# Per-pass DRAM copies of the scan's B and C rows, with the stores, broadcast loads and completion counts that go with them

A Trainium2 kernel in raw Bass, reviewed for correctness before it was run.

## The reference

~~~python
import numpy as np
import jax
import jax.numpy as jnp
def _softmax(x, axis=-1):
    return jax.nn.softmax(x, axis=axis)
def _gelu(x):
    return jax.nn.gelu(x, approximate=True)
def _silu(x):
    return jax.nn.silu(x)
def _sigmoid(x):
    return jax.nn.sigmoid(x)
def _layernorm(x, axis=-1, eps=1e-05):
    m = jnp.mean(x, axis=axis, keepdims=True)
    v = jnp.var(x, axis=axis, keepdims=True)
    return (x - m) / jnp.sqrt(v + eps)
def _scatter_add(tgt, idx, src, axis=0):
    return tgt.at[idx].add(src)
def _segment_sum(src, seg, n):
    return jax.ops.segment_sum(src, seg, n)
kernel_name = 'mk_adaln_d1_jaxref_r4_d02860'
def setup_inputs(seed: int=0):
    np.random.seed(seed)
    _w = jnp.asarray
    def _L0_attn_setup():
        import jax, jax.numpy as jnp
        import numpy as np
        D_MODEL = 256
        N_HEADS = 16
        D_FF = 1024
        D_STATE = 16
        D_CONV = 4
        EXPAND = 2
        D_INNER = D_MODEL * EXPAND
        DT_RANK = D_MODEL // 16
        BATCH = 4
        SEQ = 256
        def _ln(x, w, b):
            m = jnp.mean(x, axis=-1, keepdims=True)
            v = jnp.var(x, axis=-1, keepdims=True)
            return (x - m) / jnp.sqrt(v + 1e-05) * w + b
        key = jax.random.key(seed)
        ks = jax.random.split(key, 32)
        s = 0.02
        inp = {}
        inp['x'] = jax.random.normal(ks[0], (BATCH, SEQ, D_MODEL), jnp.float32)
        inp['ln1_w'] = jnp.ones((D_MODEL,), jnp.float32)
        inp['ln1_b'] = jnp.zeros((D_MODEL,), jnp.float32)
        inp['ln2_w'] = jnp.ones((D_MODEL,), jnp.float32)
        inp['ln2_b'] = jnp.zeros((D_MODEL,), jnp.float32)
        inp['q_w'] = jax.random.normal(ks[1], (D_MODEL, D_MODEL), jnp.float32) * s
        inp['q_b'] = jnp.zeros((D_MODEL,), jnp.float32)
        inp['k_w'] = jax.random.normal(ks[2], (D_MODEL, D_MODEL), jnp.float32) * s
        inp['k_b'] = jnp.zeros((D_MODEL,), jnp.float32)
        inp['v_w'] = jax.random.normal(ks[3], (D_MODEL, D_MODEL), jnp.float32) * s
        inp['v_b'] = jnp.zeros((D_MODEL,), jnp.float32)
        inp['o_w'] = jax.random.normal(ks[4], (D_MODEL, D_MODEL), jnp.float32) * s
        inp['o_b'] = jnp.zeros((D_MODEL,), jnp.float32)
        inp['in_proj_w'] = jax.random.normal(ks[5], (D_MODEL, 2 * D_INNER), jnp.float32) * s
        inp['conv_w'] = jax.random.normal(ks[6], (D_INNER, D_CONV), jnp.float32) * 0.2
        inp['conv_b'] = jnp.zeros((D_INNER,), jnp.float32)
        inp['x_proj_w'] = jax.random.normal(ks[7], (D_INNER, DT_RANK + 2 * D_STATE), jnp.float32) * s
        dt_std = DT_RANK ** (-0.5)
        inp['dt_w'] = jax.random.uniform(ks[8], (DT_RANK, D_INNER), jnp.float32, -dt_std, dt_std)
        dt = jnp.exp(jax.random.uniform(ks[9], (D_INNER,), jnp.float32) * (np.log(0.1) - np.log(0.001)) + np.log(0.001))
        inp['dt_b'] = dt + jnp.log(-jnp.expm1(-dt))
        A = jnp.tile(jnp.arange(1, D_STATE + 1, dtype=jnp.float32), (D_INNER, 1))
        inp['A_log'] = jnp.log(A)
        inp['D_param'] = jnp.ones((D_INNER,), jnp.float32)
        inp['ssm_out_w'] = jax.random.normal(ks[10], (D_INNER, D_MODEL), jnp.float32) * s
        inp['mix_weight'] = jnp.full((D_MODEL,), 0.5, jnp.float32)
        inp['ffn_w1'] = jax.random.normal(ks[11], (D_MODEL, D_FF), jnp.float32) * s
        inp['ffn_b1'] = jnp.zeros((D_FF,), jnp.float32)
        inp['ffn_w2'] = jax.random.normal(ks[12], (D_FF, D_MODEL), jnp.float32) * s
        inp['ffn_b2'] = jnp.zeros((D_MODEL,), jnp.float32)
        return inp
    _L0_attn_in = _L0_attn_setup()
    def _L0_ffn_setup():
        import jax, jax.numpy as jnp
        import numpy as np
        B, S, D, O, E, R, TOP_K = (4, 256, 256, 256, 8, 16, 2)
        SCALING = 32.0 / 16.0
        NEG_INF = -1000000000.0
        key = jax.random.key(seed)
        ks = jax.random.split(key, 6)
        return {'x': jax.random.normal(ks[0], (B, S, D), jnp.float32), 'base_w': jax.random.normal(ks[1], (O, D), jnp.float32) * 0.02, 'base_b': jnp.zeros((O,), jnp.float32), 'lora_A': jax.random.normal(ks[2], (E, D, R), jnp.float32) * 0.02, 'lora_B': jax.random.normal(ks[3], (E, R, O), jnp.float32) * 0.02, 'router_w': jax.random.normal(ks[4], (E, D), jnp.float32) * 0.02, 'router_b': jnp.zeros((E,), jnp.float32)}
    _L0_ffn_in = _L0_ffn_setup()
    _L0_c = _w((lambda *s: np.random.randn(*s).astype(np.float32) * 0.05)(32, 256))
    _L0_wmod = _w((lambda *s: np.random.randn(*s).astype(np.float32) * 0.05)(256, 6 * 256) * 256 ** (-0.5))
    _d = {'L0_attn_x': _L0_attn_in['x'], 'L0_attn_ln1_w': _L0_attn_in['ln1_w'], 'L0_attn_ln1_b': _L0_attn_in['ln1_b'], 'L0_attn_ln2_w': _L0_attn_in['ln2_w'], 'L0_attn_ln2_b': _L0_attn_in['ln2_b'], 'L0_attn_q_w': _L0_attn_in['q_w'], 'L0_attn_q_b': _L0_attn_in['q_b'], 'L0_attn_k_w': _L0_attn_in['k_w'], 'L0_attn_k_b': _L0_attn_in['k_b'], 'L0_attn_v_w': _L0_attn_in['v_w'], 'L0_attn_v_b': _L0_attn_in['v_b'], 'L0_attn_o_w': _L0_attn_in['o_w'], 'L0_attn_o_b': _L0_attn_in['o_b'], 'L0_attn_in_proj_w': _L0_attn_in['in_proj_w'], 'L0_attn_conv_w': _L0_attn_in['conv_w'], 'L0_attn_conv_b': _L0_attn_in['conv_b'], 'L0_attn_x_proj_w': _L0_attn_in['x_proj_w'], 'L0_attn_dt_w': _L0_attn_in['dt_w'], 'L0_attn_dt_b': _L0_attn_in['dt_b'], 'L0_attn_A_log': _L0_attn_in['A_log'], 'L0_attn_D_param': _L0_attn_in['D_param'], 'L0_attn_ssm_out_w': _L0_attn_in['ssm_out_w'], 'L0_attn_mix_weight': _L0_attn_in['mix_weight'], 'L0_attn_ffn_w1': _L0_attn_in['ffn_w1'], 'L0_attn_ffn_b1': _L0_attn_in['ffn_b1'], 'L0_attn_ffn_w2': _L0_attn_in['ffn_w2'], 'L0_attn_ffn_b2': _L0_attn_in['ffn_b2'], 'L0_ffn_base_w': _L0_ffn_in['base_w'], 'L0_ffn_base_b': _L0_ffn_in['base_b'], 'L0_ffn_lora_A': _L0_ffn_in['lora_A'], 'L0_ffn_lora_B': _L0_ffn_in['lora_B'], 'L0_ffn_router_w': _L0_ffn_in['router_w'], 'L0_ffn_router_b': _L0_ffn_in['router_b'], 'L0_c': _L0_c, 'L0_wmod': _L0_wmod}
    _x0 = _d['L0_attn_x']
    _d['L0_attn_x'] = jax.random.normal(jax.random.fold_in(jax.random.key(seed), 1), (32, 512, 256), dtype=_x0.dtype)
    del _x0
    return _d
def reference(L0_attn_x, L0_attn_ln1_w, L0_attn_ln1_b, L0_attn_ln2_w, L0_attn_ln2_b, L0_attn_q_w, L0_attn_q_b, L0_attn_k_w, L0_attn_k_b, L0_attn_v_w, L0_attn_v_b, L0_attn_o_w, L0_attn_o_b, L0_attn_in_proj_w, L0_attn_conv_w, L0_attn_conv_b, L0_attn_x_proj_w, L0_attn_dt_w, L0_attn_dt_b, L0_attn_A_log, L0_attn_D_param, L0_attn_ssm_out_w, L0_attn_mix_weight, L0_attn_ffn_w1, L0_attn_ffn_b1, L0_attn_ffn_w2, L0_attn_ffn_b2, L0_ffn_base_w, L0_ffn_base_b, L0_ffn_lora_A, L0_ffn_lora_B, L0_ffn_router_w, L0_ffn_router_b, L0_c, L0_wmod):
    def _L0_attn_ref(x, ln1_w, ln1_b, ln2_w, ln2_b, q_w, q_b, k_w, k_b, v_w, v_b, o_w, o_b, in_proj_w, conv_w, conv_b, x_proj_w, dt_w, dt_b, A_log, D_param, ssm_out_w, mix_weight, ffn_w1, ffn_b1, ffn_w2, ffn_b2):
        import jax, jax.numpy as jnp
        import numpy as np
        D_MODEL = 256
        N_HEADS = 16
        D_FF = 1024
        D_STATE = 16
        D_CONV = 4
        EXPAND = 2
        D_INNER = D_MODEL * EXPAND
        DT_RANK = D_MODEL // 16
        BATCH = 4
        SEQ = 256
        def _ln(x, w, b):
            m = jnp.mean(x, axis=-1, keepdims=True)
            v = jnp.var(x, axis=-1, keepdims=True)
            return (x - m) / jnp.sqrt(v + 1e-05) * w + b
        B, L, Dm = x.shape
        H = N_HEADS
        hd = Dm // H
        xn = _ln(x, ln1_w, ln1_b)
        q = (xn @ q_w + q_b).reshape(B, L, H, hd)
        k = (xn @ k_w + k_b).reshape(B, L, H, hd)
        v = (xn @ v_w + v_b).reshape(B, L, H, hd)
        scores = jnp.einsum('bqhd,bkhd->bhqk', q, k) * hd ** (-0.5)
        causal = jnp.tril(jnp.ones((L, L), bool))
        scores = jnp.where(causal[None, None], scores, -jnp.inf)
        attn = jax.nn.softmax(scores, axis=-1)
        attn_out = jnp.einsum('bhqk,bkhd->bqhd', attn, v).reshape(B, L, Dm) @ o_w + o_b
        xz = xn @ in_proj_w
        Di = xz.shape[-1] // 2
        x_ssm, z = (xz[..., :Di], xz[..., Di:])
        K = conv_w.shape[1]
        xp = jnp.pad(x_ssm, ((0, 0), (K - 1, 0), (0, 0)))
        x_c = sum((xp[:, j:j + L, :] * conv_w[:, j] for j in range(K))) + conv_b
        x_c = jax.nn.silu(x_c)
        x_dbc = x_c @ x_proj_w
        R = dt_w.shape[0]
        N = A_log.shape[1]
        dt = jax.nn.softplus(x_dbc[..., :R] @ dt_w + dt_b)
        Bm = x_dbc[..., R:R + N]
        Cm = x_dbc[..., R + N:]
        A = -jnp.exp(A_log)
        def step(h, inp):
            xt, dtt, Bt, Ct = inp
            h = jnp.exp(dtt[..., None] * A) * h + (xt * dtt)[..., None] * Bt[:, None, :]
            y = jnp.einsum('bn,bdn->bd', Ct, h)
            return (h, y)
        h0 = jnp.zeros((B, Di, N), x.dtype)
        _, ys = jax.lax.scan(step, h0, (x_c.swapaxes(0, 1), dt.swapaxes(0, 1), Bm.swapaxes(0, 1), Cm.swapaxes(0, 1)))
        y = ys.swapaxes(0, 1)
        y = (y + x_c * D_param) * jax.nn.silu(z)
        ssm_out = y @ ssm_out_w
        alpha = jax.nn.sigmoid(mix_weight)
        x = x + alpha * attn_out + (1.0 - alpha) * ssm_out
        h2 = _ln(x, ln2_w, ln2_b)
        ffn = jax.nn.gelu(h2 @ ffn_w1 + ffn_b1, approximate=False) @ ffn_w2 + ffn_b2
        return x + ffn
    def _L0_ffn_ref(x, base_w, base_b, lora_A, lora_B, router_w, router_b):
        import jax, jax.numpy as jnp
        import numpy as np
        B, S, D, O, E, R, TOP_K = (4, 256, 256, 256, 8, 16, 2)
        SCALING = 32.0 / 16.0
        NEG_INF = -1000000000.0
        result = jnp.einsum('bsd,od->bso', x, base_w) + base_b
        ax = jnp.einsum('bsd,edr->bser', x, lora_A)
        bax = jnp.einsum('bser,ero->bseo', ax, lora_B)
        logits = jnp.einsum('bsd,ed->bse', x, router_w) + router_b
        kth = jax.lax.top_k(logits, TOP_K)[0][..., -1:]
        masked = jnp.where(logits < kth, NEG_INF, logits)
        expert_weights = jax.nn.softmax(masked, axis=-1)
        return result + SCALING * jnp.einsum('bse,bseo->bso', expert_weights, bax)
    x = L0_attn_x
    mod = (_silu(L0_c) @ L0_wmod).reshape(L0_c.shape[0], 6, 1, -1)
    sa, ca, ga, sb, cb, gb = (mod[:, 0], mod[:, 1], mod[:, 2], mod[:, 3], mod[:, 4], mod[:, 5])
    ga = (2 * (ga >= 0) - 1) * jnp.maximum(jnp.abs(ga), 0.25)
    gb = (2 * (gb >= 0) - 1) * jnp.maximum(jnp.abs(gb), 0.25)
    h = _layernorm(x, axis=-1) * (1 + ca) + sa
    x = x + ga * _L0_attn_ref(h, L0_attn_ln1_w, L0_attn_ln1_b, L0_attn_ln2_w, L0_attn_ln2_b, L0_attn_q_w, L0_attn_q_b, L0_attn_k_w, L0_attn_k_b, L0_attn_v_w, L0_attn_v_b, L0_attn_o_w, L0_attn_o_b, L0_attn_in_proj_w, L0_attn_conv_w, L0_attn_conv_b, L0_attn_x_proj_w, L0_attn_dt_w, L0_attn_dt_b, L0_attn_A_log, L0_attn_D_param, L0_attn_ssm_out_w, L0_attn_mix_weight, L0_attn_ffn_w1, L0_attn_ffn_b1, L0_attn_ffn_w2, L0_attn_ffn_b2)
    h = _layernorm(x, axis=-1) * (1 + cb) + sb
    x = x + gb * _L0_ffn_ref(h, L0_ffn_base_w, L0_ffn_base_b, L0_ffn_lora_A, L0_ffn_lora_B, L0_ffn_router_w, L0_ffn_router_b)
    return x
_drawn_inputs = setup_inputs
def setup_inputs(seed=0):
    import zlib
    import numpy as np
    out = dict(_drawn_inputs(seed))
    spreads = {'L0_attn_ln1_w': (1.0, 0.2),
     'L0_attn_ln1_b': (0.0, 0.1),
     'L0_attn_ln2_w': (1.0, 0.2),
     'L0_attn_ln2_b': (0.0, 0.1),
     'L0_attn_q_b': (0.0, 0.1),
     'L0_attn_k_b': (0.0, 0.1),
     'L0_attn_v_b': (0.0, 0.1),
     'L0_attn_o_b': (0.0, 0.1),
     'L0_attn_conv_b': (0.0, 0.1),
     'L0_attn_D_param': (1.0, 0.2),
     'L0_attn_mix_weight': (0.5, 0.2),
     'L0_attn_ffn_b1': (0.0, 0.1),
     'L0_attn_ffn_b2': (0.0, 0.1),
     'L0_ffn_base_b': (0.0, 0.1),
     'L0_ffn_router_b': (0.0, 0.1)}
    factors = {}
    for name, (base, spread) in spreads.items():
        noise = np.random.default_rng([zlib.crc32(name.encode()), seed]).standard_normal(out[name].shape)
        drawn = base * np.exp(spread * noise) if base else spread * noise
        out[name] = jnp.asarray(drawn.astype(out[name].dtype))
    for name, factor in factors.items():
        out[name] = (out[name] * factor).astype(out[name].dtype)
    return out
~~~

## The kernel before

This version passed the check below.

Parts that the change does not touch are left out, as marked.

~~~python
from contextlib import ExitStack
import concourse.bass as bass
from concourse import mybir
ALU = mybir.AluOpType
ACT = mybir.ActivationFunctionType
F32 = mybir.dt.float32
BF16 = mybir.dt.bfloat16
AX_X = mybir.AxisListType.X
B, L, D = 32, 512, 256
P = 128
TB = L // P
KT = D // P
H, HD = 16, 16
G = 4
NG = H // G
DI = 2 * D
J = DI // P
N = 16
R = 16
K_CONV = 4
FF = 4 * D
FT = FF // P
E, LR = 8, 16
EPS = 1e-5
LORA_SCALE = 2.0
SOFTPLUS_CAP = 80.0
JP = 2
UNITS = N * J // JP
SCANS = UNITS * JP
PASSES = J // JP
PASS = SCANS // PASSES
BANKS = 3
DECAYS = 3
DECAY_BANK = [e % DECAYS for e in range(SCANS)]
if DECAYS == 3:
    DECAY_BANK[-1] = 1
RING = 8
BC_SLOTS = 4
POOL_C = [e for e in range(SCANS) if e % 8 == 7]
DVE_C = [e for e in range(SCANS) if e not in POOL_C]
Q_PART = [0, 0, 1, 1, 2, 0]
K_PART = [0, 1, 0, 1, 0, 2]
TERMS = len(Q_PART)
QK_LOADS = 7
QK_SET = [0, 1, 2, 1]
QK_ROWS = TERMS * HD
MASKED = -1e30
class Signal:
    def __init__(self, sem, per):
        self.sem, self.per = sem, per
class Batch:
    def __init__(self, reg, off):
        self.reg, self.off = reg, off
    @property
    def index(self):
        return self.off if self.reg is None else self.reg * 2 + self.off
    def next(self, n=1):
        return Batch(self.reg, self.off + n)
    def at(self, signal, n=None):
        n = signal.per if n is None else n
        fixed = self.off * signal.per + n
        return fixed if self.reg is None else self.reg * (2 * signal.per) + fixed
    def wait(self, engine, signal, n=None):
        engine.wait_ge(signal.sem, self.at(signal, n))
    def wait_last(self, engine, signal, n=None):
        n = signal.per if n is None else n
        if self.reg is None and self.off == 0:
            return
        engine.wait_ge(signal.sem, self.next(-1).at(signal, n))
class Bank:
    def __init__(self):
        self.last = None
    def fill(self, pe, b, freed_by, n):
        if self.last is not None:
            before, signal, count = self.last
            before.wait(pe, signal, count)
        self.last = b, freed_by, n
    def into_loop(self, reg):
        b, signal, n = self.last
        self.last = Batch(reg, b.off), signal, n
        self.entry = b.off, signal, n
    def out_of_loop(self, turns):
        b, signal, n = self.last
        assert self.entry == (b.off - 2, signal, n)
        self.last = Batch(None, b.off + turns - 2), signal, n
def adaln_block(nc: bass.Bass, d, out):
    ctx = ExitStack()
    with ctx:
        def sb(name, shape, dt=F32):
            return ctx.enter_context(nc.sbuf_tensor(name, shape, dt))
        def pb(name):
            return ctx.enter_context(nc.psum_tensor(name, [P, 512], F32))
        def sem(name):
            return ctx.enter_context(nc.semaphore(name))
        def sig(name, per):
            return Signal(sem(name), per)
        def dram(name, shape, dt=F32):
            return nc.dram_tensor(name, shape, dt).ap()
        mod_rows = dram("mod_rows", (B, 6 * D))
        mod_cols = dram("mod_cols", (B, P, 2 * KT))
        hres_d = dram("hres_d", (B, L, D))
        qk_d = dram("qk_d", (B, 2, 3, D, L), BF16)
        bc_d = dram("bc_d", (B, 2 * N, L))
        ones_d = dram("ones_d", (2, G, L), BF16)
        w_in = sb("w_in", [P, KT, 2 * DI])
        w_qkv = sb("w_qkv", [P, 3, KT, D])
        w_o = sb("w_o", [P, KT, D])
        w_ssm = sb("w_ssm", [P, J, D])
        w_f1 = sb("w_f1", [P, KT, FF])
        w_f2 = sb("w_f2", [P, FT, D])
        w_xp = sb("w_xp", [P, J, P])
        w_dt = sb("w_dt", [P, DI])
        w_base = sb("w_base", [P, KT, D])
        w_la = sb("w_la", [P, KT, E * LR])
        w_lb = sb("w_lb", [P, D])
        w_rt = sb("w_rt", [P, KT, E])
        ident = sb("ident", [P, P])
        identb = sb("identb", [P, P], BF16)
        mask_qk = sb("mask_qk", [P, P], BF16)
        A = sb("A", [P, J, N])
        D_par = sb("D_par", [P, J])
        conv_w = sb("conv_w", [P, J, K_CONV])
        conv_b = sb("conv_b", [P, J])
        dt_b = sb("dt_b", [P, J])
        ln1 = sb("ln1", [P, 2, KT])
        ln2 = sb("ln2", [P, 2, KT])
        qkv_b = sb("qkv_b", [P, 3, KT])
        f1_b = sb("f1_b", [P, FT])
        ob_row = sb("ob_row", [P, D])
        f2b_row = sb("f2b_row", [P, D])
        bb_row = sb("bb_row", [P, D])
        rb_row = sb("rb_row", [P, E])
        eps4 = sb("eps4", [P, TB])
        mhalf4 = sb("mhalf4", [P, TB])
        scan_in = sb("scan_in", [P, 2, 2, J, L])
        dts, us = scan_in[:, :, 0], scan_in[:, :, 1]
        xc = sb("xc", [P, J, L])
        zs = sb("zs", [P, TB, DI])
        state = sb("state", [P, RING, L])
        bc = sb("bc", [P, BC_SLOTS, 2, L])
        xt = sb("xt", [P, TB, D])
        ht = sb("ht", [P, TB, D])
        mod_a = sb("mod_a", [P, 2, D])
        xnT = sb("xnT", [P, KT, L])
        qkp = sb("qkp", [P, 3, L], BF16)
        dbc = sb("dbc", [P, L])
        qkf = dbc
        vt = sb("vt", [P, TB, H, HD + 1])
        qk_raw = ht[:].rearrange("p (n k) f -> p n k f", n=2)
        def stats_tiles(name):
            return (sb(name + "_st", [P, TB, 6]), sb(name + "_mv", [P, TB, 2]), sb(name + "_rs", [P, TB]))
        lns = [stats_tiles(f"ln{n}") for n in range(4)]
        REGION = 12288
        region = sb("region", [P, REGION])
        at = [0]
        def view(words, dt=F32):
            v = region[:, at[0]:at[0] + words]
            at[0] += words
            assert at[0] <= REGION
            return v if dt == F32 else v.bitcast(dt)
        Qs, Ks = [], []
        for s in range(3):
            Qs.append(view(G * L // 2, BF16).rearrange("p (h t) -> p h t", h=G))
            Ks.append(view(G * L // 2, BF16).rearrange("p (h t) -> p h t", h=G))
        probs = [view(G * n).rearrange("p (h t) -> p h t", h=G) for n in (L, L - P)]
        shared = at[0]
        oT = view(L)
        otok = view(TB * D).rearrange("p (t f) -> p t f", t=TB)
        aoT = view(KT * L).rearrange("p (k t) -> p k t", k=KT)
        at[0] = shared
        h2T = view(KT * L).rearrange("p (k t) -> p k t", k=KT)
        xr = view(TB * D).rearrange("p (t f) -> p t f", t=TB)
        mod_g = view(2 * D).rearrange("p (a f) -> p a f", a=2)
        def gT(b):
            return scan_in[:, b.off % 2].rearrange("p a j t -> p (a j) t")
        def ygT(b):
            return dts[:, b.off % 2]
        def nrm(b):
            return us[:, b.off % 2, 0:2].rearrange("p a (t f) -> p (a t) f", f=D)
        def ax(b):
            return us[:, b.off % 2, 2].rearrange("p (t f) -> p t f", t=TB)
        def axT(b):
            return us[:, b.off % 2, 3]
        at[0] = 0
        c_raw = view(D)
        cT = view(KT * B).rearrange("p (k b) -> p k b", k=KT)
        w_mod = view(KT * 6 * D).rearrange("p (k n) -> p k n", k=KT)
        base_raw = view(KT * D).rearrange("p (o k) -> p o k", o=KT)
        rt_raw = view(D)
        mods = view(6 * D)
        alpha = view(D)
        nalpha = view(D)
        mod_t = view(2 * KT * B).rearrange("p (b c) -> p b c", c=2 * KT)
        ones_b = view(G * L // 2, BF16)
        sgn = view(D)
        mag = view(D)
        mask_f = view(P)
        held = sb("held", [P, 1])
        x1 = sb("x1", [P, TB, D])
        mod_f = sb("mod_f", [P, 2 * KT])
        mx = sb("mx", [P, 2, 16])
        nmx = sb("nmx", [P, 16])
        mrow = sb("mrow", [16, 2, P], BF16)
        rden = sb("rden", [P, TB, G])
        lg = sb("lg", [P, TB, E])
        top = sb("top", [P, TB, 8])
        keep = sb("keep", [P, TB, E])
        ew = top
        esum = sb("esum", [P, TB])
        pY = [pb(f"pY{t}") for t in range(TB // 2)]
        pD = [pb(f"pD{i}") for i in range(DECAYS)]
        pM = [pb(f"pM{m}") for m in range(BANKS)]
        w_loaded = sem("w_loaded")
        built = sem("built")
        pool_c, dve_c, act_c, pe_c = sem("pool_c"), sem("dve_c"), sem("act_c"), sem("pe_c")
        mod_stored, ones_stored, ones_in = sem("mod_stored"), sem("ones_stored"), sem("ones_in")
        x_in, moda_in = sig("x_in", 16), sig("moda_in", 16)
        bn = [sig(f"bn{n}", TB) for n in range(4)]
        mv = [sig(f"mv{n}", TB) for n in range(4)]
        ve = [sig(f"ve{n}", 1) for n in range(4)]
        rs = [sig(f"rs{n}", 1) for n in range(4)]
        n0 = sig("n0", TB)
        h_made = sig("h_made", 3)
        hres_out = sig("hres_out", 16)
        n1 = sig("n1", TB)
        xt_ps, xt_ok = sig("xt_ps", KT), sig("xt_ok", KT)
        qk_ps, qk_f, qk_s, qk_out = sig("qk_ps", 4), sig("qk_f", 4), sig("qk_s", 16), sig("qk_out", 64)
        v_ps, v_ok = sig("v_ps", 2), sig("v_ok", 2)
        xs_ps, xs_a, xs_c, xc_ok = sig("xs_ps", J), sig("xs_a", J), sig("xs_c", 3 * J), sig("xc_ok", 1)
        xp_ps, xp_ok, bc_out = sig("xp_ps", 1), sig("xp_ok", 1), sig("bc_out", 16)
        dt_ps, dt_x, dt_m, dt_e, dt_ok, u_ok = (sig("dt_ps", J), sig("dt_x", J), sig("dt_m", 1),
                                                sig("dt_e", 2), sig("dt_ok", 1), sig("u_ok", 2))
        xd_ok, d_done = sig("xd_ok", J), sig("d_done", PASSES)
        bc_in = [[sem(f"{row}_in{s}") for s in range(BC_SLOTS)] for row in "bc"]
        a_ok, b_ok, s_ok, p_ok, y_ok = (sig("a_ok", SCANS), sig("b_ok", SCANS), sig("s_ok", SCANS),
                                        sig("p_ok", len(DVE_C)), sig("y_ok", SCANS))
        pp_ok = sig("pp_ok", len(POOL_C))
        def product_after(e):
            return (pp_ok, POOL_C.index(e) + 1) if e in POOL_C else (p_ok, DVE_C.index(e) + 1)
        def decay_read_after(e):
            return (s_ok, e + 1) if e in POOL_C else product_after(e)
        z_ps, z_raw, z_ok = sig("z_ps", TB), sig("z_raw", TB), sig("z_ok", 1)
        qks_in = [sig(f"qks_in{s}", QK_SET.count(s) * QK_LOADS * 16) for s in range(3)]
        s_ps, mx_ok = sig("s_ps", 12 * NG), sig("mx_ok", 11 * NG)
        nm_ok, mr_ok, mrow_in = sig("nm_ok", NG), sig("mr_ok", 2 * NG), sig("mrow_in", 32 * NG)
        t_ps, p_exp, pv_ok = sig("t_ps", H * TB), sig("p_exp", H * TB), sig("pv_ok", NG * TB)
        o_ev, ot_ps, rd_ok, on_ok = sig("o_ev", NG), sig("ot_ps", NG), sig("rd_ok", NG), sig("on_ok", NG)
        at_ps, at_ok, op_ps, x1p_in, x1p_ok = (sig("at_ps", KT), sig("at_ok", KT), sig("op_ps", 2),
                                               sig("x1p_in", 16), sig("x1p_ok", 2))
        gated = sig("gated", PASSES * TB // 2)
        yt_ps, yt_ok, so_ps, x1_ok = sig("yt_ps", J), sig("yt_ok", J), sig("so_ps", 2), sig("x1_ok", 2)
        n2, h2_ps, h2_ok, x1b = sig("n2", TB), sig("h2_ps", KT), sig("h2_ok", KT), sig("x1b", 1)
        f1_ps, f1_raw, g_ok = sig("f1_ps", FT), sig("f1_raw", FT), sig("g_ok", 1)
        f2_ps, r_ok = sig("f2_ps", 2), sig("r_ok", 2)
        xr_in, modg_in, modf_in, x2_ok = sig("xr_in", 16), sig("modg_in", 32), sig("modf_in", 16), sig("x2_ok", 2)
        n3, h3_ps, h3_ok = sig("n3", TB), sig("h3_ps", KT), sig("h3_ok", KT)
        rt_ps, rt_c, ex_ok, ew_ok = sig("rt_ps", 1), sig("rt_c", 7), sig("ex_ok", 1), sig("ew_ok", 4)
        la_ps, ax_ok, axt_ps, axt_ok = sig("la_ps", 1), sig("ax_ok", 1), sig("axt_ps", 1), sig("axt_ok", 1)
        out_ps, o_sum, o_gb, o_fin, out_done = (sig("out_ps", 2), sig("o_sum", 2), sig("o_gb", 1),
                                                sig("o_fin", 1), sig("out_done", 16))
        block = ctx.enter_context(nc.Block())
        def last_of_attention(b, eng):
            b.wait(eng, op_ps)
        def drive(eng, order, step, banks=()):
            def turn(b, first, last):
                for name, shift in order:
                    if not (first and shift < 0 or last and shift > 0):
                        step(name, b.next(shift))
            for name, shift in order:
                if shift > 0:
                    step(name, Batch(None, 0))
            turn(Batch(None, 0), True, False)
            turn(Batch(None, 1), False, False)
            with eng.Fori(0, (B - 4) // 2) as i:
                for bank in banks:
                    bank.into_loop(i)
                turn(Batch(i, 2), False, False)
                turn(Batch(i, 3), False, False)
            for bank in banks:
                bank.out_of_loop(B - 4)
            turn(Batch(None, B - 2), False, False)
            turn(Batch(None, B - 1), False, True)
            for name, shift in order:
                if shift < 0:
                    step(name, Batch(None, B - 1))
        def parity(b):
            return b.off % 2
        @block.sync
        def _(sp):
            n_loads = [0]
            def load(dst, src):
                n_loads[0] += 1
                sp.dma_start(dst, src).then_inc(w_loaded, 16)
            sp.wait_ge(built, CLEARED)
            load(c_raw[0:B, :], d["c"])
            load(w_mod, d["wmod"].rearrange("(k p) n -> p k n", p=P))
            load(w_in[:], d["in_proj_w"].rearrange("(k p) n -> p k n", p=P))
            load(qk_raw[:, 0], d["q_w"].rearrange("(k p) n -> p k n", p=P))
            load(qk_raw[:, 1], d["k_w"].rearrange("(k p) n -> p k n", p=P))
            load(w_qkv[:, 2], d["v_w"].rearrange("(k p) n -> p k n", p=P))
            load(w_o[:], d["o_w"].rearrange("(k p) n -> p k n", p=P))
            load(w_ssm[:], d["ssm_out_w"].rearrange("(j p) n -> p j n", p=P))
            load(w_f1[:], d["ffn_w1"].rearrange("(k p) n -> p k n", p=P))
            load(w_f2[:], d["ffn_w2"].rearrange("(f p) n -> p f n", p=P))
            load(w_dt[0:R, :], d["dt_w"])
            load(base_raw, d["base_w"].rearrange("(o p) k -> p o k", p=P))
            load(rt_raw[0:E, :], d["router_w"])
            load(w_lb[:], d["lora_B"].rearrange("e r o -> (e r) o"))
            load(A[:], d["A_log"].rearrange("(j p) n -> p j n", p=P))
            load(conv_w[:], d["conv_w"].rearrange("(j p) k -> p j k", p=P))
            for row, name in ((ob_row, "o_b"), (f2b_row, "ffn_b2"), (bb_row, "base_b"), (rb_row, "router_b")):
                load(row[:], d[name].partition_broadcast(P))
            load(alpha, d["mix_weight"].partition_broadcast(P))
            with nc.allow_non_contiguous_dma(reason="small vectors, one element per partition"):
                load(w_xp[:, :, 0:R + 2 * N], d["x_proj_w"].rearrange("(j p) n -> p j n", p=P))
                for k in range(KT):
                    load(w_la[:, k, :].rearrange("p (e r) -> p e r", e=E),
                         d["lora_A"][:, k * P:(k + 1) * P, :].rearrange("e p r -> p e r"))
                load(D_par[:], d["D_param"].rearrange("(j p) -> p j", p=P))
                load(conv_b[:], d["conv_b"].rearrange("(j p) -> p j", p=P))
                load(dt_b[:], d["dt_b"].rearrange("(j p) -> p j", p=P))
                load(f1_b[:], d["ffn_b1"].rearrange("(j p) -> p j", p=P))
                for n, w in enumerate(("w", "b")):
                    load(ln1[:, n], d["ln1_" + w].rearrange("(j p) -> p j", p=P))
                    load(ln2[:, n], d["ln2_" + w].rearrange("(j p) -> p j", p=P))
                load(qkv_b[:, 2], d["v_b"].rearrange("(j p) -> p j", p=P))
                for n, w in enumerate(("q", "k")):
                    for g in range(NG):
                        rows = slice(g % 2 * G * HD, (g % 2 + 1) * G * HD)
                        load(qkv_b[rows, n, g // 2:g // 2 + 1],
                             d[w + "_b"][g * G * HD:(g + 1) * G * HD].rearrange("(h r) -> r h", h=G))
            assert n_loads[0] == N_LOADS, n_loads[0]
            sp.wait_ge(dve_c, MODS_DONE)
            sp.dma_start(ones_d.rearrange("o h t -> o (h t)"), ones_b[0:2, :]).then_inc(ones_stored, 16)
            sp.wait_ge(ones_stored, 16)
            sp.dma_start(mod_rows, mods[0:B, :]).then_inc(mod_stored, 16)
            sp.dma_start(mod_cols.rearrange("b p c -> p b c"), mod_t).then_inc(mod_stored, 16)
            sp.wait_ge(mod_stored, 32)
            sp.wait_ge(dve_c, DVE_SETUP)
            for s in range(3):
                sp.dma_start(Ks[s][QK_ROWS:QK_ROWS + 2], ones_d).then_inc(ones_in, 16)
            def bc_row(b, k, row):
                slot = k % BC_SLOTS
                before, last = (b, k - BC_SLOTS) if k >= BC_SLOTS else (b.next(-1), k - BC_SLOTS + UNITS)
                if k == 0:
                    b.wait(sp, bc_out)
                if before.reg is not None or before.off >= 0:
                    for e in range(JP * last, JP * last + JP):
                        if row == 0:
                            before.wait(sp, b_ok, e + 1)
                        else:
                            before.wait(sp, *product_after(e))
                sp.dma_start(bc[:, slot, row], bc_d[:, row * N + k % N][b.index].partition_broadcast(P))\
                  .then_inc(bc_in[row][slot], 16)
            def step(name, b):
                if name[:2] in ("rb", "rc"):
                    bc_row(b, int(name[2:]), int(name[1] == "c"))
                elif name == "load":
                    b.wait_last(sp, hres_out)
                    b.wait_last(sp, h_made)
                    sp.dma_start(xt[:], d["x"][b.index].rearrange("(t p) f -> p t f", p=P)).then_inc(x_in.sem, 16)
                    sp.dma_start(mod_a[:].rearrange("p a f -> p (a f)"),
                                 mod_rows[b.index, 0:2 * D].partition_broadcast(P)).then_inc(moda_in.sem, 16)
                elif name == "l1a":
                    b.wait(sp, h_made)
                    sp.dma_start(hres_d[b.index].rearrange("(t p) f -> p t f", p=P), xt[:]).then_inc(hres_out.sem, 16)
                elif name[:2] == "qk":
                    n = int(name[2])
                    b.wait(sp, qk_s, 4 * n + 4)
                    sp.dma_start(qk_d[b.index, n // 2, :, (n % 2) * P:(n % 2 + 1) * P].rearrange("c p t -> p c t"),
                                 qkp[:]).then_inc(qk_out.sem, 16)
                elif name == "xp":
                    b.wait(sp, xp_ok)
                    sp.dma_start(bc_d[b.index], dbc[R:R + 2 * N, :]).then_inc(bc_out.sem, 16)
                elif name[:2] == "ld":
                    g = int(name[2])
                    s = QK_SET[g]
                    if g == 0:
                        b.wait(sp, qk_out)
                    if g == 3:
                        b.wait(sp, t_ps, 2 * G * TB)
                    else:
                        b.wait_last(sp, t_ps, (4 if g == 1 else g + 1) * G * TB)
                    q_src, k_src = (qk_d[b.index, op, :, g * G * HD:(g + 1) * G * HD]
                                    .rearrange("c (r h) t -> c r (h t)", h=G) for op in range(2))
                    pair = 2 * HD
                    for part in range(2):
                        sp.dma_start(Qs[s][part * pair:(part + 1) * pair],
                                     q_src[part:part + 1].broadcast_to([2, HD, G * L])).then_inc(qks_in[s].sem, 16)
                        sp.dma_start(Ks[s][part * pair:(part + 1) * pair], k_src[0:2]).then_inc(qks_in[s].sem, 16)
                    sp.dma_start(Qs[s][2 * pair:2 * pair + HD], q_src[2]).then_inc(qks_in[s].sem, 16)
                    sp.dma_start(Qs[s][2 * pair + HD:3 * pair], q_src[0]).then_inc(qks_in[s].sem, 16)
                    sp.dma_start(Ks[s][2 * pair:3 * pair], k_src[0:3:2]).then_inc(qks_in[s].sem, 16)
                elif name[:2] == "mt":
                    g = int(name[2])
                    b.wait(sp, mr_ok, 2 * g + 2)
                    for part in range(2):
                        dst = Qs[QK_SET[g]][QK_ROWS + part:QK_ROWS + part + 1].rearrange("o h (q p) -> o (h q) p", p=P)
                        sp.dma_start(dst, mrow[:, part, :]).then_inc(mrow_in.sem, 16)
                elif name == "x1p":
                    b.wait_last(sp, x2_ok, 1)
                    b.wait(sp, hres_out)
                    sp.dma_start(x1[:], hres_d[b.index].rearrange("(t p) f -> p t f", p=P)).then_inc(x1p_in.sem, 16)
                elif name == "xr":
                    last_of_attention(b, sp)
                    b.wait(sp, at_ok)
                    b.wait_last(sp, o_fin)
                    b.wait_last(sp, h3_ok)
                    sp.dma_start(xr, d["x"][b.index].rearrange("(t p) f -> p t f", p=P)).then_inc(xr_in.sem, 16)
                    for a, col in ((0, 2), (1, 5)):
                        sp.dma_start(mod_g[:, a], mod_rows[b.index, col * D:(col + 1) * D].partition_broadcast(P))\
                          .then_inc(modg_in.sem, 16)
                    sp.dma_start(mod_f[:], mod_cols[b.index]).then_inc(modf_in.sem, 16)
                elif name == "put":
                    b.wait(sp, o_fin)
                    sp.dma_start(out[b.index].rearrange("(t p) f -> p t f", p=P), nrm(b)).then_inc(out_done.sem, 16)
            drive(sp, ORDER["SP"], step)
            sp.wait_ge(out_done.sem, 16 * B)
            sp.wait_ge(hres_out.sem, 16 * B)
            sp.wait_ge(qk_out.sem, 64 * B)
            sp.wait_ge(bc_out.sem, 16 * B)
        @block.gpsimd
        def _(pool):
            count = [0]
            def link(ins):
                count[0] += 1
                ins.then_inc(pool_c, 1)
                pool.wait_ge(pool_c, count[0])
            for tile, value in ((c_raw, 0.0), (rt_raw, 0.0), (w_xp[:], 0.0), (w_dt[:], 0.0)):
                nc.gpsimd.memset(tile, value).then_inc(built, 1)
            nc.gpsimd.memset(eps4[:], EPS).then_inc(built, 1)
            nc.gpsimd.memset(mhalf4[:], -0.5).then_inc(built, 1)
            nc.gpsimd.memset(vt[:], 1.0).then_inc(built, 1)
            nc.gpsimd.memset(ones_b, 1.0).then_inc(built, 1)
            link(nc.gpsimd.memset(ident[:], 0.0))
            nc.gpsimd.affine_select(out=ident[:], in_=ident[:], compare_op=ALU.not_equal, fill=1.0,
                                    base=0, pattern=[[-1, P]], channel_multiplier=1).then_inc(built, 1)
            link(nc.gpsimd.memset(mask_f, 0.0))
            nc.gpsimd.affine_select(out=mask_f, in_=mask_f, compare_op=ALU.is_ge, fill=MASKED,
                                    base=0, pattern=[[-1, P]], channel_multiplier=1).then_inc(built, 1)
            def rstd(b, n):
                b.wait(pool, mv[n])
                nc.gpsimd.tensor_tensor(lns[n][2][:], lns[n][1][:, :, 1], eps4[:], ALU.add).then_inc(ve[n].sem, 1)
                b.wait(pool, ve[n])
                nc.gpsimd.tensor_tensor(lns[n][2][:], lns[n][2][:], mhalf4[:], ALU.pow).then_inc(rs[n].sem, 1)
            def row(ap):
                return ap.unsqueeze(1).broadcast_to([P, TB, D])
            def row_in(b, k, row):
                return Signal(bc_in[row][k % BC_SLOTS], 16 * UNITS // BC_SLOTS), 16 * (k // BC_SLOTS + 1)
            def times_c(b, e):
                slot = state[:, e % RING]
                b.wait(pool, s_ok, e + 1)
                b.wait(pool, *row_in(b, e // JP, 1))
                nc.gpsimd.tensor_tensor(slot, slot, bc[:, e // JP % BC_SLOTS, 1, :], ALU.mult).then_inc(pp_ok.sem, 1)
            def fill_state(b, e):
                k = e // JP
                if e == 0:
                    b.wait(pool, u_ok)
                b.wait(pool, *row_in(b, k, 0))
                if e >= RING:
                    b.wait(pool, y_ok, e - RING + 1)
                else:
                    b.wait_last(pool, y_ok, SCANS + e - RING + 1)
                nc.gpsimd.tensor_tensor(state[:, e % RING], us[:, parity(b), k // N * JP + e % JP, :],
                                        bc[:, k % BC_SLOTS, 0, :], ALU.mult).then_inc(b_ok.sem, 1)
            def step(name, b):
                if name[:4] == "fill":
                    fill_state(b, int(name[4:]))
                elif name[:2] == "pc":
                    times_c(b, int(name[2:]))
                elif name == "l0s":
                    rstd(b, 0)
                elif name == "l0a":
                    b.wait(pool, n0)
                    b.wait(pool, moda_in)
                    b.wait_last(pool, xt_ps)
                    nc.gpsimd.tensor_tensor(ht[:], xt[:], row(mod_a[:, 1, :]), ALU.mult).then_inc(h_made.sem, 1)
                elif name == "l0b":
                    b.wait(pool, h_made, 1)
                    nc.gpsimd.tensor_tensor(ht[:], ht[:], row(mod_a[:, 0, :]), ALU.add).then_inc(h_made.sem, 1)
                elif name == "l0c":
                    b.wait(pool, h_made, 2)
                    nc.gpsimd.tensor_tensor(xt[:], ht[:], row(ob_row[:]), ALU.add).then_inc(h_made.sem, 1)
                elif name == "l1s":
                    rstd(b, 1)
                elif name in ("u0", "u1"):
                    par = parity(b)
                    half = slice(int(name[1]) * J // 2, (int(name[1]) + 1) * J // 2)
                    b.wait(pool, dt_ok)
                    nc.gpsimd.tensor_tensor(us[:, par, half], dts[:, par, half], xc[:, half], ALU.mult)\
                      .then_inc(u_ok.sem, 1)
                elif name == "l2s":
                    rstd(b, 2)
                elif name == "f1_0":
                    b.wait(pool, n2)
                    nc.gpsimd.tensor_tensor(x1[:], x1[:], row(f2b_row[:]), ALU.add).then_inc(x1b.sem, 1)
                elif name == "x2":
                    b.wait(pool, r_ok)
                    b.wait(pool, modg_in)
                    b.wait(pool, xr_in)
                    nc.gpsimd.tensor_tensor(nrm(b), x1[:], row(mod_g[:, 0, :]), ALU.mult).then_inc(x2_ok.sem, 1)
                elif name == "x2b":
                    b.wait(pool, x2_ok, 1)
# ... lines 504 to 506 left out
                elif name == "gb":
                    b.wait(pool, o_sum)
                    nc.gpsimd.tensor_tensor(nrm(b), nrm(b), row(mod_g[:, 1, :]), ALU.mult).then_inc(o_gb.sem, 1)
                elif name == "put":
                    b.wait(pool, o_gb)
# ... lines 512 to 515 left out
        def _(act):
# ... lines 517 to 524 left out
            def decay(b, e):
                k = e // JP
                j, n = k // N * JP + e % JP, k % N
                if e == 0:
                    b.wait(act, dt_ok)
                scanned = (DECAY_BANK + DECAY_BANK[:e])[::-1].index(DECAY_BANK[e])
                if scanned < e:
                    b.wait(act, *decay_read_after(e - 1 - scanned))
# ... lines 533 to 536 left out
            def step(name, b):
# ... lines 538 to 548 left out
                elif name[:2] == "qk":
# ... lines 550 to 553 left out
                    else:
                        b.wait_last(act, qk_s)
                        b.wait_last(act, dt_ps)
                        b.wait_last(act, bc_out)
                    act.activation(qkf[:], pM[bank_of(name)][:], ACT.Identity, bias=qkv_b[:, n // 2, n % 2:n % 2 + 1])\
                       .then_inc(qk_f.sem, 1)
# ... lines 560 to 575 left out
                elif name == "xp":
                    b.wait(act, xp_ps)
                    b.wait(act, qk_s)
                    act.activation(dbc[:], pM[bank_of(name)][:], ACT.Copy).then_inc(xp_ok.sem, 1)
                elif name[:2] == "dt":
                    j = int(name[2])
# ... lines 582 to 656 left out
        def _(pe):
# ... lines 658 to 691 left out
            def y_part(t, jj):
                at_ = t % 2 * JP * P + jj * P
                return pY[t // 2][:, at_:at_ + P]
            def skip_part(b, jp):
                b.wait(pe, xd_ok)
                if jp:
                    b.wait(pe, gated, jp * TB // 2)
                else:
                    b.wait_last(pe, gated)
                for t in range(TB):
                    for jj in range(JP):
                        ins = pe.matmul(y_part(t, jj), xc[:, jp * JP + jj, t * P:(t + 1) * P], ident[:],
                                        is_transpose=True, start=(t % 2 == 0 and jj == 0), stop=False,
                                        skip_group_check=True)
# ... lines 706 to 729 left out
            def step(name, b):
# ... lines 731 to 763 left out
                elif name == "xp":
                    b.wait(pe, xc_ok)
                    ps = next_bank(name, b, xp_ok, 1)
                    for j in range(J):
                        ins = pe.matmul(ps[:], w_xp[:, j, :], xc[:, j], start=(j == 0), stop=(j == J - 1))
                    ins.then_inc(xp_ps.sem, 1)
                elif name[:2] == "dt":
                    j = int(name[2])
                    b.wait(pe, xp_ok)
                    ps = next_bank(name, b, dt_x, j + 1)
                    pe.matmul(ps[:], w_dt[:, j * P:(j + 1) * P], dbc[:], start=True, stop=True)\
                      .then_inc(dt_ps.sem, 1)
                elif name in ("z0", "z1", "z2", "z3"):
# ... lines 777 to 899 left out
        def _(dve):
# ... lines 901 to 967 left out
            def times_c(b, e):
                slot = e // JP % BC_SLOTS
                b.wait(dve, s_ok, e + 1)
                b.wait(dve, Signal(bc_in[1][slot], 16 * UNITS // BC_SLOTS), 16 * (e // JP // BC_SLOTS + 1))
                v.tensor_tensor(state[:, e % RING], pD[DECAY_BANK[e]][:], bc[:, slot, 1, :], ALU.mult)\
                 .then_inc(p_ok.sem, 1)
            def step(name, b):
# ... lines 975 to 1072 left out
                elif name in ("gate0", "gate1"):
                    jp = int(name[4])
                    b.wait(dve, y_ok, (jp + 1) * PASS)
                    b.wait(dve, z_ok)
                    for n in range(TB // 2):
                        z = zs[:, 2 * n:2 * n + 2, jp * JP * P:(jp + 1) * JP * P]
                        v.tensor_tensor(z, z, pY[n][:].rearrange("p (t f) -> p t f", t=2), ALU.mult)\
                         .then_inc(gated.sem, 1)
# ... lines 1081 to 1144 left out
MAX_FILLS = ([(3, [h]) for h in range(G)] + [(2, [h]) for h in range(G)]
             + [(1, [0, 1]), (1, [2, 3]), (0, [0, 1, 2, 3])])
N_LOADS = 41
CLEARED = 4
BUILT = 10
MODS_READY = 16
MODS_DONE = MODS_READY + 1
DVE_SETUP = MODS_DONE + 10 + BANKS
def parse(text):
    return [(name.lstrip("+-"), {"-": -1, "+": 1}.get(name[0], 0)) for name in text.split()]
ORDER = {engine: parse(text) for engine, text in {
# ... lines 1156 to 1213 left out
PLACE = {}
# ... lines 1215 to 1233 left out
_INS = ["x", "ln1_w", "ln1_b", "ln2_w", "ln2_b", "q_w", "q_b", "k_w", "k_b", "v_w", "v_b", "o_w", "o_b",
        "in_proj_w", "conv_w", "conv_b", "x_proj_w", "dt_w", "dt_b", "A_log", "D_param", "ssm_out_w",
        "mix_weight", "ffn_w1", "ffn_b1", "ffn_w2", "ffn_b2"]
_INS = {**{n: "L0_attn_" + n for n in _INS},
        **{n: "L0_ffn_" + n for n in ("base_w", "base_b", "lora_A", "lora_B", "router_w", "router_b")},
        "c": "L0_c", "wmod": "L0_wmod"}
def kernel(**inputs):
# ... lines 1241 to 1246 left out
    for name, full in _INS.items():
        a = _np.ascontiguousarray(inputs[full])
        arrays[f"in_{name}_dram"] = a
        args[name] = nc.dram_tensor(f"in_{name}_dram", a.shape, _mybir.dt.from_np(a.dtype), kind="ExternalInput").ap()
    out = nc.dram_tensor("out_dram", (B, L, D), _mybir.dt.float32, kind="ExternalOutput").ap()
# ... lines 1252 to 1255 left out
~~~

## The change

The selective scan runs in two passes over the channel blocks, and both passes broadcast the same 32 rows of B and C from DRAM scratch. The change gives each pass its own copy: `bc_d` gains a `PASSES` dimension, and the `xp` step stores `dbc[R:R + 2 * N, :]` once per pass. Each pass's first row load waits only for the store of its own copy, so the first pass can start while the second copy is still being written. The `bc_out` totals are scaled to match.

~~~diff
--- before.py
+++ after.py
@@ -99,9 +99,9 @@
         mod_rows = dram("mod_rows", (B, 6 * D))
         mod_cols = dram("mod_cols", (B, P, 2 * KT))
         hres_d = dram("hres_d", (B, L, D))
         qk_d = dram("qk_d", (B, 2, 3, D, L), BF16)
-        bc_d = dram("bc_d", (B, 2 * N, L))
+        bc_d = dram("bc_d", (B, PASSES, 2 * N, L))
         ones_d = dram("ones_d", (2, G, L), BF16)
         w_in = sb("w_in", [P, KT, 2 * DI])
         w_qkv = sb("w_qkv", [P, 3, KT, D])
         w_o = sb("w_o", [P, KT, D])
@@ -226,9 +226,9 @@
         xt_ps, xt_ok = sig("xt_ps", KT), sig("xt_ok", KT)
         qk_ps, qk_f, qk_s, qk_out = sig("qk_ps", 4), sig("qk_f", 4), sig("qk_s", 16), sig("qk_out", 64)
         v_ps, v_ok = sig("v_ps", 2), sig("v_ok", 2)
         xs_ps, xs_a, xs_c, xc_ok = sig("xs_ps", J), sig("xs_a", J), sig("xs_c", 3 * J), sig("xc_ok", 1)
-        xp_ps, xp_ok, bc_out = sig("xp_ps", 1), sig("xp_ok", 1), sig("bc_out", 16)
+        xp_ps, xp_ok, bc_out = sig("xp_ps", 1), sig("xp_ok", 1), sig("bc_out", 16 * PASSES)
         dt_ps, dt_x, dt_m, dt_e, dt_ok, u_ok = (sig("dt_ps", J), sig("dt_x", J), sig("dt_m", 1),
                                                 sig("dt_e", 2), sig("dt_ok", 1), sig("u_ok", 2))
         xd_ok, d_done = sig("xd_ok", J), sig("d_done", PASSES)
         bc_in = [[sem(f"{row}_in{s}") for s in range(BC_SLOTS)] for row in "bc"]
@@ -341,17 +341,17 @@
                 sp.dma_start(Ks[s][QK_ROWS:QK_ROWS + 2], ones_d).then_inc(ones_in, 16)
             def bc_row(b, k, row):
                 slot = k % BC_SLOTS
                 before, last = (b, k - BC_SLOTS) if k >= BC_SLOTS else (b.next(-1), k - BC_SLOTS + UNITS)
-                if k == 0:
-                    b.wait(sp, bc_out)
+                if k % N == 0:
+                    b.wait(sp, bc_out, 16 * (k // N + 1))
                 if before.reg is not None or before.off >= 0:
                     for e in range(JP * last, JP * last + JP):
                         if row == 0:
                             before.wait(sp, b_ok, e + 1)
                         else:
                             before.wait(sp, *product_after(e))
-                sp.dma_start(bc[:, slot, row], bc_d[:, row * N + k % N][b.index].partition_broadcast(P))\
+                sp.dma_start(bc[:, slot, row], bc_d[b.index, k // N, row * N + k % N].partition_broadcast(P))\
                   .then_inc(bc_in[row][slot], 16)
             def step(name, b):
                 if name[:2] in ("rb", "rc"):
                     bc_row(b, int(name[2:]), int(name[1] == "c"))
@@ -370,9 +370,10 @@
                     sp.dma_start(qk_d[b.index, n // 2, :, (n % 2) * P:(n % 2 + 1) * P].rearrange("c p t -> p c t"),
                                  qkp[:]).then_inc(qk_out.sem, 16)
                 elif name == "xp":
                     b.wait(sp, xp_ok)
-                    sp.dma_start(bc_d[b.index], dbc[R:R + 2 * N, :]).then_inc(bc_out.sem, 16)
+                    for jp in range(PASSES):
+                        sp.dma_start(bc_d[b.index, jp], dbc[R:R + 2 * N, :]).then_inc(bc_out.sem, 16)
                 elif name[:2] == "ld":
                     g = int(name[2])
                     s = QK_SET[g]
                     if g == 0:
@@ -417,9 +418,9 @@
             drive(sp, ORDER["SP"], step)
             sp.wait_ge(out_done.sem, 16 * B)
             sp.wait_ge(hres_out.sem, 16 * B)
             sp.wait_ge(qk_out.sem, 64 * B)
-            sp.wait_ge(bc_out.sem, 16 * B)
+            sp.wait_ge(bc_out.sem, 16 * PASSES * B)
         @block.gpsimd
         def _(pool):
             count = [0]
             def link(ins):
~~~

## The check

The check is the build for the chip, then a run in the instruction-level simulator with its race detector on. The run must end, and the outputs must be finite and agree with the reference within bounds. The ways it can end:

A. it passes
B. a data race: two accesses to the same memory (SBUF, PSUM or DRAM) that nothing orders, a PSUM bank conflict among them
C. a semaphore race: a wait that different increments can meet, or an increment or clear that is not ordered with a wait and can change what the wait sees
D. deadlock or hang: instructions wait on each other for ever, whether the build finds the cycle, the simulator stops, or the run times out
E. NaN or inf turns up in an output or on the way
F. wrong values: finite, but they differ from the reference by more than the check allows
G. a read of memory that was never written or still holds another tile's data, or an access out of bounds
H. the build refuses the kernel: no space, an operand or instruction that the hardware rules do not allow, or a check of the builder such as low-precision accumulation
I. the chip stops the program with an error

## The review, before the run

**Numbers.** `PASSES = J // JP = 2`, `UNITS = 32` and `N = 16`, so `k // N` is 0 for k = 0..15 and 1 for k = 16..31. This agrees with `j = k // N * JP + e % JP`. `bc_out.per` becomes 32, so `Batch.at` gives 32b + n for both static and register-held batches.

**Indices and shapes (safe).**
- `bc_d[b.index, k // N, row * N + k % N]` is a 1-D row of L. A dynamic index followed by static ones already appears in `qk_d[b.index, n // 2, :, ...]`, and `partition_broadcast` on a row with a dynamic index already appears with `mod_rows`.
- The store target `bc_d[b.index, jp]` is [32, 512], matching `dbc[R:R + 2 * N, :]`.
- Both copies hold the same values, so numerics are unchanged once the data has landed.

**Reuse of `dbc` (safe).** The next batch's `qk` step overwrites `qkf`, which is `dbc`, after `b.wait_last(act, bc_out)`. The default count is now the full 32, so both stores must have finished reading.

**Reuse of `bc` slots (safe).** The `b_ok` and `product_after` waits are unchanged, and each row and slot keeps its own `bc_in` semaphore.

**Across batches (safe).** ScalarE's `xp` for b+1 follows its `qk` steps, which wait for all 32 counts of batch b. The stores of b+1 therefore cannot help meet a wait for b. Each batch has its own DRAM region, so no store overwrites rows still being read.

**Deadlock (safe).** Each batch adds exactly 32. The waits are 32b+16 at k = 0 and 32b+32 at k = 16, and the end wait is `16 * PASSES * B`. All are reachable, and the `xp` step issues both stores without waiting between them.

**The place that deserves the least trust** is `b.wait(sp, bc_out, 16 * (k // N + 1))` at k = 0. The `xp` step issues
`for jp in range(PASSES): sp.dma_start(bc_d[b.index, jp], ...).then_inc(bc_out.sem, 16)`
back to back. Two DMAs are then in flight on one semaphore, each worth 16, with nothing between them.

For batch 0 the wait is for 16 out of a possible 32. Copy 0 completing meets it, and so would 16 counts from copy 1. On the chip a mixture such as 8 + 8 also meets it, because the increments arrive one per SDMA engine. The Trainium skill's DMA page says that DMAs from one issuing engine do not complete in FIFO order, and that two DMAs in flight must not share a semaphore on which a partial total is waited for. Issue order on SP is therefore no defence.

If the wait passes early, `rb0` and `rc0` read `bc_d[b, 0, ...]` while its store may still be writing. In `bc_row` the loads for k = 1..15 wait only on slot reuse, so nothing there gives them a stronger ordering than the wait at k = 0. The wait at k = 16 is sound because 32b+32 needs both stores in full.

The visible old code avoids this pattern. `bc_out` had a single store per batch. `mod_stored` has two stores but waits for the full 32. `bc_in` has a semaphore per row and slot. `qk_out` also has several stores, but SP's `ld0` waits for the full 64.

A race detector should object to the ambiguous wait itself, since either store's increment can satisfy it. The same fault could instead surface as an unordered DRAM write and read of `bc_d[b, 0]`. It passes only if the checker treats DMAs from one queue as completing in order.

Chances: A 13%, B 11%, C 71%, D 1%, E 0.5%, F 1%, G 1%, H 1%, I 0.5%.

Forecast: C.

## The result

The version failed with a semaphore race.

~~~text
SemaphoreRace: SP (I-128) waits for semaphore $145 bc_out >= 16, which can be met by SP (I-117) (incremented it to 16) and also by SP (I-118) (incremented it to 32): on hardware the wait may pass after either.
~~~

## The repair

A later version passed the same check. Against the failing version:

~~~diff
--- before.py
+++ after.py
@@ -337,19 +337,19 @@
             sp.dma_start(mod_cols.rearrange("b p c -> p b c"), mod_t).then_inc(mod_stored, 16)
             sp.wait_ge(mod_stored, 32)
             sp.wait_ge(dve_c, DVE_SETUP)
             for s in range(3):
                 sp.dma_start(Ks[s][QK_ROWS:QK_ROWS + 2], ones_d).then_inc(ones_in, 16)
             def bc_row(b, k, row):
                 slot = k % BC_SLOTS
                 before, last = (b, k - BC_SLOTS) if k >= BC_SLOTS else (b.next(-1), k - BC_SLOTS + UNITS)
                 if k % N == 0:
-                    b.wait(sp, bc_out, 16 * (k // N + 1))
+                    b.wait(sp, bc_out)
                 if before.reg is not None or before.off >= 0:
                     for e in range(JP * last, JP * last + JP):
                         if row == 0:
                             before.wait(sp, b_ok, e + 1)
                         else:
                             before.wait(sp, *product_after(e))
                 sp.dma_start(bc[:, slot, row], bc_d[b.index, k // N, row * N + k % N].partition_broadcast(P))\
                   .then_inc(bc_in[row][slot], 16)
             def step(name, b):
~~~

## Why

**The lines.** The `xp` step issues both copies back to back on one semaphore:

`for jp in range(PASSES):`
`sp.dma_start(bc_d[b.index, jp], dbc[R:R + 2 * N, :]).then_inc(bc_out.sem, 16)`

The row loads then wait for a part of that total:

`if k % N == 0:`
`b.wait(sp, bc_out, 16 * (k // N + 1))`

**The arithmetic.** `bc_out` has `per` = 16 * 2 = 32, and `Batch.at` gives `off * per + n`. For batch 0 the wait at k = 0 is 0 * 32 + 16 = 16. Each of the two stores adds 16, so the count goes from 0 to 32 in that batch.

The tool names these as I-117 (to 16) and I-118 (to 32). The waiter is I-128, later on the same engine. No other printed wait on `bc_out` has the value 16: k = 16 gives 32 in batch 0, later batches start at 32b + 16, and ScalarE's `b.wait_last(act, bc_out)` uses the full 32.

**Why it is a race.** The wait is meant to say that copy 0 has landed. The count says only that 16 increments have arrived. In the simulated run I-117 brought the count to 16, but nothing orders all of I-118's increments after all of I-117's. Both are on SP, and between the two issues SP waits for nothing.

If some of I-118's increments arrive before the last of I-117's, the wait can pass while copy 0 is unfinished. The load that follows then reads `bc_d[b.index, 0, ...]`, which is the region of copy 0.

The wait at k = 16 has no such doubt. It asks for 32b + 32, which needs every increment of both stores. The next batch cannot supply any of them early: ScalarE refills `dbc` for batch b+1 only after `b.wait_last(act, bc_out)` in the `qk` step, and SP's next stores wait for `xp_ok` after that.

**The repair.** Its one changed line is `b.wait(sp, bc_out)`. With `n` left out, `wait` uses `signal.per`, so k = 0 now waits for 32b + 32. Only the completion of both stores can give that value.

This cures the fault as well as satisfying the check. When the wait passes, copy 0 and copy 1 have both landed, so every load ordered after it reads finished data.

The price is the overlap the partial wait was to give: the first pass no longer starts while copy 1 is being written. At k = 16 the same value is asked for again, so that wait adds nothing once SP has passed the one at k = 0.

The extra `PASSES` dimension, the two stores, the scaled `per`, the new load index and the end wait `16 * PASSES * B` all stay in the passing version. None of them alone was the fault.

A semaphore per copy, with ScalarE's reuse wait and the end wait covering both, is meant to keep the early start and make each wait name one store (not run).

**Not settled.** Both `rb0` and `rc0` make the wait for 16 in batch 0, and the step order is left out, so the message alone does not say which of them I-128 is. The tool message reports only the ambiguous wait, so it does not show whether a data race on `bc_d` would also have been reported, nor whether any value came out wrong.

## On a chip

It can do harm on a chip: the Trainium skill's DMA page says a DMA's increments come from up to 16 engines that finish independently, and that a later DMA's increments can fill the count of an earlier one on a shared semaphore, so 16 may be reached with copy 0 incomplete. The broadcast loads of B and C could then read bytes of `bc_d` that the store has not yet written, and the scan could give wrong values with no error. How often that would happen is not shown; only the checker's report was seen.

## The review in hindsight

The forecast of C was right, and the place named as deserving the least trust is the wait in the tool's message. The deciding step was to put numbers on the k = 0 wait: a threshold of 16 against two stores of 16 each, issued one after the other on one semaphore. The comparison with `mod_stored` and `qk_out`, whose several stores are waited for in full in the printed waits, showed what a safe form looks like in this kernel. That full-count form is the one the repair took. The review also separated the sound wait at k = 16 from the unsound one at k = 0.

## What to carry to other kernels

When one store becomes several on the same semaphore, look again at every wait on it: only the full total of the stores in flight says which data has landed. While both are in flight, a wait for the first 16 of 32 does not name the first DMA, even when both were issued in order by one engine. For transfers in flight together, either wait for the full count before the first read, as the passing version does, or give each transfer that must be told apart its own semaphore. With either form, check that no later store can add to the semaphore before the wait is met, and that the waits guarding reuse of the source cover every store.
